# A change to a kernel

A Trainium2 kernel in raw Bass. Each change is traced through the code before it is run; then its result is given, and at the end why.

## The inputs

From the reference program:

~~~python
kernel_name = 'mk_conv_attn_hybrid_d2_conv_nchw384_r2_b14d8f'
~~~

The reference program's inputs, by name, type and shape:

~~~text
x: float32 [4, 192, 32, 32]
L0_conv_x_proj_weight: float32 [4, 38, 192]
L0_conv_dt_projs_weight: float32 [4, 192, 6]
L0_conv_dt_projs_bias: float32 [4, 192]
L0_conv_A_logs: float32 [768, 16]
L0_conv_Ds: float32 [768]
L0_conv_ln_weight: float32 [192]
L0_conv_ln_bias: float32 [192]
L1_attn_qkv_w: float32 [576, 192]
L1_attn_qkv_b: float32 [576]
L1_attn_proj_w: float32 [192, 192]
L1_attn_proj_b: float32 [192]
L1_attn_bias_table: float32 [19, 12]
L1_ffn_gate_w: float32 [192, 4]
L1_ffn_gate_b: float32 [4]
L1_ffn_w1: float32 [4, 192, 768]
L1_ffn_b1: float32 [4, 768]
L1_ffn_w2: float32 [4, 768, 192]
L1_ffn_b2: float32 [4, 192]
~~~

## The kernel

This version passes the check below. Parts that the changes do not touch are left out, as marked.

~~~python
from contextlib import ExitStack
import concourse.bass as bass
from concourse import mybir
F32 = mybir.dt.float32
BF16 = mybir.dt.bfloat16
ALU = mybir.AluOpType
ACT = mybir.ActivationFunctionType
AX = mybir.AxisListType
NB = 4
D = 192
HC = 96
HH = WW = 32
L = HH * WW
CH = 512
K = 4
N = 16
R = 6
GN_CH = 6
DD = 8
BLK = 32
NBLK = HC // BLK
SUB = BLK // DD
TILES = HC // DD
UNITS = 2 * K
HEADS = 12
DH = 16
QPART = 3
# ... lines 28 to 30 left out
START = 1
COL_DTB, COL_DS, COL_LNW, COL_LNB, COL_Q, COL_K, COL_PB = 0, 8, 16, 18, 20, 22, 24
NCOL = 26
class Own:
    def __init__(self, eng, sem):
        self.eng, self.sem, self.n = eng, sem, 0
    def __call__(self, ins):
        ins.then_inc(self.sem, 1)
        self.n += 1
        return ins
    def wait(self):
        self.eng.wait_ge(self.sem, self.n)
def prepare(nc, w, s):
# ... lines 44 to 51 stand in the diff
        wdt_rows = sb("wdt_rows", [HC, 2 * K, R])
        group = sb("group", [HC, HC])
        stats = sb("stats", [HC, 2 * NB, 2, 6])
# ... lines 55 to 58 left out
        shift = sb("shift_x", [HC, 2 * NB])
# ... lines 60 to 68 left out
        with nc.Block() as block:
            @block.sync
            def _(sp):
                for b in range(NB):
                    sp.dma_start(s.X[:, b, :, :], w.x[b].rearrange("(f p) h w -> p f (h w)", p=HC)).then_inc(x_in[b], 16)
# ... lines 74 to 96 left out
            def _(pool):
                pool.memset(s.eps5[:], 1e-5).then_inc(gp, 1)
                own = 1
# ... lines 100 to 105 left out
                step(pool.affine_select(out=s.ident[:], in_=s.ident[:], compare_op=ALU.not_equal, fill=1.0,
                                        base=0, pattern=[[-1, 128]], channel_multiplier=1))
# ... lines 108 to 110 left out
                step(pool.affine_select(out=g3, in_=g3, compare_op=ALU.is_ge, fill=0.0, base=0,
                                        pattern=[[-GN_CH, HC // GN_CH], [0, GN_CH]], channel_multiplier=1))
                pool.affine_select(out=g3, in_=g3, compare_op=ALU.is_ge, fill=0.0, base=GN_CH - 1,
                                   pattern=[[GN_CH, HC // GN_CH], [0, GN_CH]], channel_multiplier=-1).then_inc(masks, 1)
                pool.memset(s.average[:], 1.0 / D)
                step(pool.memset(s.ident_bf[:], 0.0))
                step(pool.affine_select(out=s.ident_bf[:], in_=s.ident_bf[:], compare_op=ALU.not_equal, fill=1.0,
                                        base=0, pattern=[[-1, 128]], channel_multiplier=1))
                step(pool.memset(s.sum_sel[:], 0.0))
                sel = s.sum_sel[:].rearrange("p (h c) -> p h c", c=32)
                step(pool.affine_select(out=sel, in_=sel, compare_op=ALU.not_equal, fill=1.0, base=-DH,
                                        pattern=[[-32, 4], [0, 32]], channel_multiplier=1))
                step(pool.memset(s.spread_sel[:], 0.0))
                v = s.spread_sel[:].rearrange("p s (d n) -> p s d n", d=DD)
                for part in range(QPART):
                    step(pool.affine_select(out=v, in_=v, compare_op=ALU.not_equal, fill=1.0, base=-BLK * part,
                                            pattern=[[-DD, SUB], [-1, DD], [0, N]], channel_multiplier=1))
                step(pool.memset(s.state_sel[:], 1.0))
                step(pool.affine_select(out=s.state_sel[:], in_=s.state_sel[:], compare_op=ALU.is_ge, fill=0.0, base=0,
# ... lines 130 to 136 stand in the diff
                pe.wait_ge(rows_in, 6 * 16)
                pe.transpose(ps[0:HC, 0, 0:NCOL], rows[:], s.ident[0:NCOL, 0:NCOL]).then_inc(pe_small, 1)
                pe.wait_ge(a_in, 16)
                pe.transpose(ps[:, 0, 32:32 + HC], a_rows[:], s.ident[0:HC, 0:HC]).then_inc(pe_small, 1)
# ... lines 141 to 160 left out
            def _(v):
                own = Own(v, dve)
# ... lines 163 to 190 left out
                own.wait()
                v.sem_inc(shift_ready, 1)
# ... lines 193 to 197 left out
                own.wait()
                for k in range(K):
                    for f in range(2):
# ... lines 201 to 203 left out
                        own(v.tensor_copy(s.w_xd[:, k % 2, f, 64 + BLK * r:64 + BLK * r + 2 * N], row[:, R:R + 2 * N]))
                v.wait_ge(aexp, 1)
                own(v.tensor_scalar(s.a_neg[:], a_exp[:], -1.0, None, ALU.mult))
                own.wait()
                own(v.tensor_reduce(s.d_sum[:], s.cols[:, COL_DS:COL_DS + 8].rearrange("p (k f) -> p f k", f=2),
                                    AX.X, ALU.add))
                own.wait()
                v.wait_ge(gp, 3)
                for f in range(2):
# ... lines 213 to 225 stand in the diff
        xd = sb("xd", [128, 2, L])
        dt = sb("dt", [HC, L])
        soft = sb("soft", [HC, L])
        dtu = sb("dtu", [HC, L])
        parts = sb("parts", [HC, QPART, L], BF16)
        stack = sb("stack", [HC, 2, NBLK, L], BF16)
        decay = sb("decay", [128, DR, L])
        rep = sb("rep", [128, L])
        hs = sb("hs", [128, HR, L])
        psU = ctx.enter_context(nc.psum_tensor("psU", [128, UR, CH], F32))
        psY = ctx.enter_context(nc.psum_tensor("psY", [128, 2, CH], F32))
        psP = ctx.enter_context(nc.psum_tensor("psP", [128, 2, CH], F32))
        landed = [sem(f"landed{i}") for i in range(DR)]
# ... lines 239 to 244 left out
        scan_done = sem("scan_done")
        hc_ready = sem("hc_ready")
# ... lines 247 to 250 left out
        exp_own, log_ready = sem("exp_own"), sem("log_ready")
        dt_ready, dt_stored = sem("dt_ready"), sem("dt_stored")
        dtu_ready, dtu_stored = sem("dtu_ready"), sem("dtu_stored")
# ... lines 254 to 259 stand in the diff
        def order(ui):
            f, p, r = ui // 4, ui // 2 % 2, ui % 2
            return f, p, r, p + 2 * r
        def rows_of(t):
            return BLK * (t % NBLK) + DD * (t // NBLK)
# ... lines 265 to 276 stand in the diff
                pe.sem_inc(scan_done, S0)
                pe.sem_inc(summed, SUM0 - 2)
                for first in (y_taken, hc_ready):
                    pe.sem_inc(first, START)
                def inputs(out, nb, p, c):
                    for h in range(2):
                        m = pe.matmul(out, s.w_xd[:, p, h, :], turned(s.X[:, nb, h, :], p)[:, 16 * c:16 * c + 16, :],
                                      start=(h == 0), stop=(h == 1))
                    m.then_inc(xd_proj, 1)
                def steps(nu, c):
                    f, p, r, k = order(nu)
                    pe.matmul(psP[0:HC, c, :], s.w_dt[BLK * r:BLK * r + R, p, HC * f:HC * f + HC],
                              xd[BLK * r:BLK * r + R, p, CH * c:CH * c + CH], start=True, stop=True).then_inc(z_proj, 1)
                def remainder(c, known, ready):
# ... lines 291 to 294 left out
                    m.then_inc(ready, 1)
                def skip(b, f, c):
                    pe.matmul(psY[0:HC, c, :], s.d_diag[:, f, :], s.X[:, b, f, CH * c:CH * c + CH], start=True, stop=False)
                def sum_states(n, ui, trip, c):
                    p = order(ui)[1]
                    if c == 0:
                        pe.wait_ge(hc_ready, n * TILES + (TILES + 3 * trip + 3 + START))
# ... lines 302 to 315 left out
                pe.wait_ge(dtu_ready, 1)
                pe.wait_ge(hi_ready, 1)
                for c in range(2):
                    remainder(c, 1, rest_ready)
                for c in range(2):
                    pe.wait_ge(mid_ready, c + 1)
                    remainder(c, 2, tail_ready)
# ... lines 323 to 330 stand in the diff
                        f, p, r, k = order(ui)
                        nb, nu = unit_ahead(b, ui)
                        pe.wait_ge(stacked[ui % 2], in_stack(b, ui))
                        for t in range(TILES):
                            gg, j = t // NBLK, t % NBLK
                            for c in range(2):
                                q = 2 * t + c
                                g = n * (2 * TILES) + q
                                pos = c if r == 0 else 1 - c
                                if t not in POOL_TILES:
                                    pe.wait_ge(scan_done, g + (S0 - UR + 1))
                                    pe.matmul(psU[:, q % UR, :], s.spread_sel[:, gg, :],
                                              stack[:, ui % 2, j, CH * pos:CH * pos + CH],
# ... lines 344 to 350 stand in the diff
                                        if ui in XD_UNITS:
                                            pe.wait_ge(xd_ready, b * 4 + (2 * XD_UNITS[ui] + 6))
                                        pe.wait_ge(dtu_ready, n + 2)
                                        pe.wait_ge(hi_ready, n + 2)
                                    remainder(c, 1, rest_ready)
                                if t == 7:
                                    pe.wait_ge(mid_ready, n * 2 + (c + 3))
                                    remainder(c, 2, tail_ready)
                                if t == 9:
                                    if c == 0:
                                        pe.wait_ge(xd_ready, nb * 4 + (2 * order(nu)[1] + 2))
                                    pe.wait_ge(lo_ready, n * 2 + (c + 3))
                                    steps(nu, c)
                                if t % 3 == 0:
                                    if t == 6 and ui % 4 == 0:
                                        if c == 0:
                                            pe.wait_ge(y_taken, b * 2 + (ui // 4 + 1 + START))
# ... lines 368 to 376 left out
            def _(act):
# ... lines 378 to 389 left out
                def part(i, n1, c, rest, ready):
# ... lines 391 to 413 left out
                with act.Fori(0, NB, 1) as b:
                    for ui in range(UNITS):
                        n = b * UNITS + ui
                        f, p, r, k = order(ui)
                        nb, nu = unit_ahead(b, ui)
                        for t in range(TILES):
                            col = k * (D // DD) + TILES * f + rows_of(t) // DD
                            to = at = decay[:, t % DR, :]
                            if t in POOL_TILES:
                                to = psU[:, 2 * t % UR:2 * t % UR + 2, :]
# ... lines 424 to 426 left out
                                act.wait_ge(scan_done, n * (2 * TILES) + (2 * t - 2 + S0))
                            act.wait_ge(landed[t % DR], n * (16 * TILES // DR) + (16 * (t // DR) + 16))
                            nc.scalar.activation(to, at, ACT.Exp,
                                                 scale=s.a_neg[:, col:col + 1]).then_inc(decay_ready, 1)
                            if t == 2 and ui in XD_UNITS:
# ... lines 432 to 439 stand in the diff
                                take(b if ui else (b + (NB - 1)) % NB, 1 - f, n * SUB)
                            if t == 6:
                                for c in range(2):
                                    part(1, n + 1, c, rest_ready, mid_ready)
                            if t == 8:
                                for c in range(2):
                                    part(2, n + 1, c, tail_ready, lo_ready)
                            if t == 10:
                                act.wait_ge(dtu_ready, n + 2)
# ... lines 449 to 455 left out
            def _(pool):
                pool.memset(hs[:], 0.0).then_inc(hc_ready, TILES)
                with pool.Fori(0, NB, 1) as b:
                    for ui in range(UNITS):
                        n = b * UNITS + ui
                        f, p, r, k = order(ui)
                        slot = 2 * p + r
                        nb, nu = unit_ahead(b, ui)
                        nf, np_ = order(nu)[0:2]
                        pool.wait_ge(bc_landed[slot], b * 32 + 32)
                        for t in range(TILES):
# ... lines 467 to 469 left out
                            pool.tensor_tensor(h, h, bc[:, slot, 1, :], ALU.mult).then_inc(hc_ready, 1)
                            if t + 3 in POOL_TILES:
                                i = POOL_TILES.index(t + 3)
                                pool.wait_ge(rep_landed, n * (16 * len(POOL_TILES)) + (16 * i + 16))
                                pool.tensor_tensor(rep[:], rep[:], bc[:, slot, 0, :], ALU.mult).then_inc(rep_ready, 1)
# ... lines 475 to 477 left out
                            if t == 11:
                                pool.wait_ge(tail_ready, n * 2 + 4)
                                pool.wait_ge(dtu_stored, n * 32 + 64)
                                pool.wait_ge(dt_ready, n + 3)
# ... lines 482 to 488 stand in the diff
                    f, p, r, k = order(ui)
                    t = q // 2
# ... lines 491 to 498 left out
                    v.tensor_tensor(u, u, bc[:, 2 * p + r, 0, CH * pos:CH * pos + CH], ALU.mult).then_inc(dbu_ready, 1)
                for n1 in range(2):
# ... lines 501 to 506 left out
                    v.tensor_tensor(dtu[:], dt[:], s.X[:, 0, 0, :], ALU.mult).then_inc(dtu_ready, 1)
                with v.Fori(0, NB, 1) as b:
                    for ui in range(UNITS):
# ... lines 510 to 512 left out
                        for q in range(2 * TILES):
# ... lines 514 to 539 left out
                            v.tensor_tensor_scan(h, da, du, init, ALU.mult, ALU.add).then_inc(scan_done, 1)
            @block.sync
            def _(sp):
                def keep_dt(slot):
                    sp.dma_start(s.dt_dram[slot], dt[:]).then_inc(dt_stored, 16)
                def keep_dtu(slot):
                    first = rows_of(POOL_TILES[0])
                    step = rows_of(POOL_TILES[1]) - first
                    src = dtu[first:first + DD, :]
                    sp.dma_start(s.dtu_dram[slot, 0], src).then_inc(dtu_stored, 16)
                    sp.dma_start(s.dtu_dram[slot, 1], dtu[first + step:first + step + DD, :]).then_inc(dtu_stored, 16)
                def keep_xd(p):
                    sp.dma_start(s.bc_dram[p], xd[64:128, p, :]).then_inc(xd_stored, 16)
                def load_dt(slot, t):
                    d = rows_of(t)
                    src = s.dt_dram[slot, d:d + DD, :].unsqueeze(1).broadcast_to([DD, N, L])
                    sp.dma_start(decay[:, t % DR, :], src).then_inc(landed[t % DR], 16)
# ... lines 557 to 572 stand in the diff
                sp.wait_ge(xd_stored, 32)
                load_bc(0)
                sp.wait_ge(dt_ready, 1)
                keep_dt(0)
                sp.wait_ge(dtu_ready, 1)
                keep_dtu(0)
                sp.wait_ge(dt_stored, 16)
                for t in range(DR):
# ... lines 581 to 589 stand in the diff
                    for ui in range(UNITS):
                        n = b * UNITS + ui
                        sp.wait_ge(dt_ready, n + 2)
                        keep_dt((ui + 1) % 4)
                        for t in range(TILES):
                            if t == TILES - DR:
                                sp.wait_ge(dt_stored, n * 16 + 32)
                                sp.sem_inc(rows_kept, 1)
                            sp.wait_ge(scan_done, n * (2 * TILES) + (2 * t + 2 + S0))
                            if t + DR < TILES:
                                load_dt(ui % 4, t + DR)
                            else:
                                load_dt((ui + 1) % 4, t + DR - TILES)
                            if t == POOL_TILES[0]:
                                load_rep(ui % 2, 1)
                            if t == 1:
                                sp.wait_ge(dtu_ready, n + 2)
# ... lines 607 to 625 stand in the diff
                            if t == POOL_TILES[1]:
                                sp.wait_ge(dtu_stored, n * 32 + 64)
                                load_rep((ui + 1) % 2, 0)
                for i in range(DR):
# ... lines 630 to 636 stand in the diff
    with ExitStack() as ctx:
        def sb(name, shape, dt=F32):
            return ctx.enter_context(nc.sbuf_tensor(tag + name, shape, dt))
        def sem(name):
            return ctx.enter_context(nc.semaphore(tag + name))
# ... lines 642 to 644 left out
        ps_mean = ctx.enter_context(nc.psum_tensor(tag + "ps_mean", [HC, 2, CH], F32))
# ... lines 646 to 651 left out
        def part(t, i, f):
            return t[:, i // 2, f, CH * (i % 2):CH * (i % 2) + CH]
        more = after(ctx, sb, sem, normed) if after else {}
# ... lines 655 to 733 left out
        cleared = sem("cleared")
# ... lines 735 to 756 left out
def qkv(nc, w, s):
    with ExitStack() as ctx:
        def sb(name, shape, dt=F32):
            return ctx.enter_context(nc.sbuf_tensor(name, shape, dt))
        def sem(name):
            return ctx.enter_context(nc.semaphore(name))
# ... lines 763 to 768 left out
        SLOTS = 3
        val = sb("val", [HC, SLOTS, L])
        rest = sb("qrest", [HC, SLOTS, L])
# ... lines 772 to 777 stand in the diff
        ps_v = ctx.enter_context(nc.psum_tensor("ps_v", [128, VRING, CH], F32))
        ps_mean = ctx.enter_context(nc.psum_tensor("ps_mean", [HC, CH], F32))
        ps_var = ctx.enter_context(nc.psum_tensor("ps_var", [HC, CH], F32))
# ... lines 781 to 784 left out
            sem("w_in"), sem("vb_in"), sem("p_in"), sem("tab_ext"), sem("tab_in"), sem("last_in"))
        pool_ready, w_turned, w_taken, q_proj, q_taken, v_proj, v_taken = (
# ... lines 787 to 792 stand in the diff
        squared, log_ready, dev_ready = sem("squared"), sem("log_ready"), sem("dev_ready")
        stored = [sem(f"stored{i}") for i in range(SLOTS)]
# ... lines 795 to 797 left out
        def norm_step(i, first, second):
# ... lines 799 to 801 left out
        with nc.Block() as block:
            @block.sync
            def _(sp):
                sp.dma_start(w_rows[:], w.qkvw.rearrange("(m p) d -> p m d", p=HC)).then_inc(w_in, 16)
                sp.dma_start(vb[:], w.qkvb[2 * D:3 * D].rearrange("(o d) -> o d", o=1).broadcast_to([128, D])).then_inc(vb_in, 16)
# ... lines 807 to 809 left out
                sp.dma_start(last_row[:], w.table[18:19, :].broadcast_to([19, HEADS])).then_inc(last_in, 16)
                sp.wait_ge(tab_ext, 32)
                win = bass.AP(s.ext[:, :].tensor, 0, [[HEADS, 19], [1, 19 * HEADS]])
                sp.dma_start(hankel[:].rearrange("p e h -> p (e h)"), win).then_inc(tab_in, 16)
                for i in range(NQ):
                    b, qk, f = i // 4, i // 2 % 2, i % 2
                    sp.wait_ge(lo_ready, i + 1)
# ... lines 817 to 824 stand in the diff
                    if c >= 2:
                        pool.wait_ge(mean_ready, c - 1)
# ... lines 827 to 831 left out
                    pool.tensor_tensor(q[:, 0, :], q[:, 0, :], q[:, 1, :], ALU.add).then_inc(sq_ready, 1)
                for stage in (add_halves, add_squares):
# ... lines 834 to 848 stand in the diff
                def mean(c):
                    pe.wait_ge(both_ready, c + 1)
                    if c:
# ... lines 852 to 892 left out
                for g in range(3):
                    for f in range(2):
                        t = pe.transpose(ps_w[:, g, HC * f:HC * f + HC],
# ... lines 896 to 902 stand in the diff
                def square(c):
                    act.wait_ge(centred, c + 1)
# ... lines 905 to 940 left out
            def _(v):
# ... lines 942 to 964 left out
                for i in range(NQ + 1):
                    if i < NQ:
# ... lines 967 to 973 left out
                        v.wait_ge(hi_ready, i + 1)
                        if i >= SLOTS:
                            v.wait_ge(mid_ready, i - SLOTS + 1)
                        v.tensor_tensor(rest[:, i % SLOTS, :], val[:, i % SLOTS, :], parts[:, i % SLOTS, 0, :],
                                        ALU.subtract).then_inc(rest_ready, 1)
                    if i:
                        v.wait_ge(mid_ready, i)
                        v.tensor_tensor(parts[:, (i - 1) % SLOTS, 2, :], rest[:, (i - 1) % SLOTS, :],
                                        parts[:, (i - 1) % SLOTS, 1, :],
                                        ALU.subtract).then_inc(lo_ready, 1)
                v.wait_ge(p_in, 16)
                v.wait_ge(pool_ready, 1)
                for f in range(2):
                    v.tensor_copy(p_pad[:, f, :, :, 0:DH].rearrange("p g j c -> p (g j) c"),
                                  p_rows[:, f, :].rearrange("p (g c) -> p g c", c=DH))
                    t = v.tensor_copy(p_pad[:, f, 0, 0, DH:DH + 1], s.cols[:, COL_PB + f:COL_PB + f + 1])
# ... lines 990 to 1001 stand in the diff
        def sb(name, shape, dt=F32):
            return ctx.enter_context(nc.sbuf_tensor(name, shape, dt))
        def sem(name):
            return ctx.enter_context(nc.semaphore(name))
        Q_PARTS, K_PARTS = [0, 0, 1, 1, 0, 2], [0, 1, 0, 1, 2, 0]
        KQ = DH * len(Q_PARTS)
        KM = KQ + QPART
        NHG = 3
        GH = 4
        KT = L // 128
        HALF = 2 * NHG * KT
        MAXES = GH * KT * 2
# ... lines 1014 to 1021 left out
        P = sb("P", [128, 2, GH, CH])
        v_now = sb("v_now", [128, KT, HEADS, 32])
# ... lines 1024 to 1026 left out
        R = 3
        ps1 = ctx.enter_context(nc.psum_tensor("ps1", [128, R, CH], F32))
        ps2 = ctx.enter_context(nc.psum_tensor("ps2", [128, R, CH], F32))
        assert NHG * MAXES % R == 0 and HALF * GH % R == 0
        psO = ctx.enter_context(nc.psum_tensor("psO", [128, CH], F32))
# ... lines 1032 to 1037 left out
        exp_done = sem("exp_done")
        pv_done = sem("pv_done")
        o_taken = sem("o_taken")
        misc_ready = sem("misc_ready")
        misc_taken = sem("misc_taken")
        own = sem("own_at")
# ... lines 1044 to 1064 left out
        with nc.Block() as block:
# ... lines 1066 to 1098 left out
            def _(sp):
# ... lines 1100 to 1115 left out
                with sp.Fori(0, NB, 1) as b:
                    for hg in range(NHG):
                        sp.wait_ge(misc_taken, b * MISC + (3 * hg + 2))
                        maxima(b * NHG + (hg + 1), (hg + 1) % NHG)
                        sp.wait_ge(s2_ready, (b * HALF + (hg + 1) * 2 * KT) * GH)
# ... lines 1121 to 1124 left out
            def _(pe):
                pe.sem_inc(max_done, R - 1)
                pe.sem_inc(exp_done, R)
                pe.sem_inc(pv_done, 1 + START)
                pe.sem_inc(on_ready, 1 + START)
                pe.sem_inc(o_taken, START)
                def first_scores(u, i, hg):
                    head, qt, c = u // (2 * KT), u // 2 % KT, u % 2
                    pe.wait_ge(max_done, i * MAXES + u)
                    corner = qt == 0 and c == 1
                    bank = (hg * MAXES + u) % R
# ... lines 1136 to 1142 stand in the diff
                    pe.wait_ge(exp_done, sl * GH + (head + 1))
                    bank = (((2 * hg + qc) * KT + kt) * GH + head) % R
                    corner = qc == 0 and kt == KT - 1
# ... lines 1146 to 1166 stand in the diff
                                 s.ident_bf[:]).then_inc(misc_ready, 1)
                def spread_sums(use, half, hb):
                    pe.wait_ge(o_taken, half + 1 + START)
                    pe.wait_ge(misc_taken, use)
                    pe.matmul(psM[:, :], s.sum_sel[:], o_raw[:, hb, :], start=True, stop=True).then_inc(misc_ready, 1)
                def project(b, x):
                    c, f = x // 2, x % 2
                    pe.wait_ge(misc_taken, b * MISC + (1 + PROJ[x]))
                    pe.wait_ge(on_ready, b * (2 * NHG) + (2 * NHG + c) + START)
# ... lines 1176 to 1186 left out
                def half_of(b, hg, qc, before):
                    half = b * (2 * NHG) + (2 * hg + qc)
                    nb, nhg, ni = step_ahead(b, hg, 1 + qc)
                    if qc == 0:
                        pe.wait_ge(nm_in, (b * NHG + (hg + 1)) * 16)
                        pe.wait_ge(v_set, b * NHG + (hg + 1))
                    else:
                        pe.wait_ge(stack_in[nhg], (nb + 1) * (2 * len(Q_PARTS) * 16))
                    for kt in range(KT):
                        sl = half * KT + kt
                        if kt:
                            late = (sl - 1, hg, kt - 1, half)
                        else:
                            late = (sl - 1, before[1], KT - 1, half - 1) if before else None
                        for x in range(GH):
# ... lines 1202 to 1209 stand in the diff
                            else:
                                spread_sums(before[0] * MISC + (1 + LAST_SUMS), half - 1, 1)
                        if kt == 1 and qc == 1:
                            pe.wait_ge(nmp_ready, b * NHG + (hg + 2))
                            turn_maxima(b * MISC + (1 + 3 * hg))
                        if kt >= 6 and hg == NHG - 1 and qc == 1:
                            project(b, kt - 6)
                        if kt >= 6 and hg == 0 and qc == 0 and before:
                            project(before[0], kt - 4)
                def halves(b, later):
                    for d, hg, qc in later:
                        half_of(b + d if d else b, hg, qc, (b, NHG - 1) if d else (b, hg - (1 - qc)))
                half_of(0, 0, 0, None)
                with pe.Fori(0, NB - 1, 1) as b:
# ... lines 1224 to 1231 stand in the diff
            @block.scalar
            def _(act):
                def read_sums(half, qc):
                    act.wait_ge(pv_done, half * KT + (KT + 1) + START)
                    act.wait_ge(on_ready, half + START)
                    nc.scalar.copy(o_raw[:, qc, :], psO[:, :]).then_inc(o_taken, 1)
                def log_sums(use, half):
                    act.wait_ge(misc_ready, use + 1)
                    act.wait_ge(on_ready, half + 1 + START)
# ... lines 1241 to 1245 left out
                def half_of(b, hg, qc, before):
                    half = b * (2 * NHG) + (2 * hg + qc)
# ... lines 1248 to 1250 left out
                    for kt in range(KT):
                        sl = half * KT + kt
                        act.wait_ge(pv_done, sl + START)
                        for head in range(GH):
                            act.wait_ge(s2_ready, sl * GH + (head + 1))
                            bank = (((2 * hg + qc) * KT + kt) * GH + head) % R
# ... lines 1257 to 1270 left out
                half = NB * 2 * NHG - 1
# ... lines 1272 to 1275 left out
            def _(v):
# ... lines 1277 to 1299 left out
                def half_of(b, hg, qc, before):
                    half = b * (2 * NHG) + (2 * hg + qc)
                    nb, nhg, ni = step_ahead(b, hg, 1 + qc)
# ... lines 1303 to 1328 left out
        cleared = sem("cleared")
# ... lines 1330 to 1349 left out
def experts(nc, w, s):
    with ExitStack() as ctx:
        def sb(name, shape, dt=F32):
            return ctx.enter_context(nc.sbuf_tensor(name, shape, dt))
        def sem(name):
            return ctx.enter_context(nc.semaphore(name))
# ... lines 1356 to 1371 left out
        b1_turned, logits, logits_taken, logits_turned, own, gates_ready = (
            sem("b1_turned"), sem("logits"), sem("logits_taken"), sem("logits_turned"), sem("own_ex"),
            sem("gates_ready"))
# ... lines 1375 to 1380 left out
        turned = sem("turned")
        summed = sem("res_ready")
        stored = [sem(f"res_out{c}") for c in range(2)]
# ... lines 1384 to 1526 left out
def program(nc, ins, out):
# ... lines 1528 to 1531 left out
    with ExitStack() as ctx:
        def sb(name, shape, dt=F32):
            return ctx.enter_context(nc.sbuf_tensor(name, shape, dt))
        s = Views()
        s.Y = sb("Y", [HC, NB, 2, L])
        s.cols = sb("cols", [HC, NCOL])
        s.ident = sb("ident", [128, 128])
# ... lines 1539 to 1541 left out
        s.one = sb("one", [128, 1])
        s.eps5 = sb("eps5", [128, 1])
        s.qk_dram = nc.dram_tensor("qk_parts", (NB, 2, QPART, D, L), BF16, kind="Internal").ap()
# ... lines 1545 to 1556 stand in the diff
            s.d_diag = sb2("d_diag", [HC, 2, HC])
            s.minus_bf = sb2("minus_bf", [HC, HC], BF16)
            s.a_neg = sb2("a_neg", [128, HC])
            s.spread_sel = sb2("spread_sel", [HC, SUB, 128], BF16)
            s.state_sel = sb2("state_sel", [128, SUB, BLK])
            prepare(nc, w, s)
            scan(nc, w, s)
        with ExitStack() as c2:
# ... lines 1565 to 1573 stand in the diff
                conv_out(nc, w, s)
            with nc.sbuf_tensor("Zq", [HC, NB, 2, L], F32) as z:
                s.Z = z
                qkv(nc, w, s)
            attention(nc, w, s)
        with ExitStack() as c2:
            def sb2(name, shape, dt=F32):
                return c2.enter_context(nc.sbuf_tensor(name, shape, dt))
# ... lines 1582 to 1595 left out
def kernel(**inputs):
# ... lines 1597 to 1602 left out
    for name in _INS:
        a = _np.ascontiguousarray(inputs[name])
        arrays[f"in_{name}_dram"] = a
        args.append(nc.dram_tensor(f"in_{name}_dram", a.shape, _mybir.dt.from_np(a.dtype), kind="ExternalInput").ap())
# ... lines 1607 to 1611 left out
~~~

## The check

Each version is built for the chip and then run in the instruction-level simulator with its race detector on. The run must end, and the outputs must be finite and agree with the reference within bounds. A version can fail by a data race, a semaphore race, a deadlock, NaN or inf, wrong values, a read of memory that it has not written, or a refusal by the build. The simulator fills memory that was never written with NaN and refuses most reads of bytes that still belong to an earlier tile.

## Change 1, to the kernel above

~~~diff
--- before.py
+++ after.py
@@ -44,8 +44,10 @@
     with ExitStack() as ctx:
         def sb(name, shape, dt=F32):
             return ctx.enter_context(nc.sbuf_tensor(name, shape, dt))
+        sems = []
         def sem(name):
-            return ctx.enter_context(nc.semaphore(name))
+            sems.append(nc.alloc_semaphore(name))
+            return sems[-1]
         rows = sb("rows", [NCOL, HC])
         a_rows = sb("a_rows", [HC, 128])
         wx = sb("wx", [R + 2 * N, K, D])
@@ -130,7 +132,6 @@
                                         pattern=[[N * DD, SUB], [-N, BLK]], channel_multiplier=1))
                 pool.affine_select(out=s.state_sel[:], in_=s.state_sel[:], compare_op=ALU.is_ge, fill=0.0, base=N - 1,
                                    pattern=[[-N * DD, SUB], [N, BLK]], channel_multiplier=-1).then_inc(masks, 1)
-                pool.memset(s.X[:, NB, :, :], 0.0)
             @block.tensor
             def _(pe):
                 pe.wait_ge(gp, 3)
@@ -213,13 +214,15 @@
                     own(v.tensor_scalar(s.d_diag[:, f, :], s.ident[0:HC, 0:HC], s.d_sum[:, f:f + 1], None, ALU.mult))
                 own(v.tensor_scalar(s.minus_bf[:], s.ident[0:HC, 0:HC], -1.0, None, ALU.mult))
                 own.wait()
+        nc.clear_and_free_semaphores(sems)
+        nc.all_engine_barrier()
 def scan(nc, w, s):
     with ExitStack() as ctx:
         def sb(name, shape, dt=F32):
             return ctx.enter_context(nc.sbuf_tensor(name, shape, dt))
         def sem(name):
             return ctx.enter_context(nc.semaphore(name))
-        HR, DR, UR = 8, 4, 4
+        HR, DR, UR = 8, 6, 4
         POOL_TILES = (5, 11)
         U_TILES = TILES - len(POOL_TILES)
         bc = sb("bc", [128, 4, 2, L])
@@ -254,6 +257,7 @@
         hi_ready, mid_ready, lo_ready = sem("hi_ready"), sem("mid_ready"), sem("lo_ready")
         rest_ready, tail_ready = sem("rest_ready"), sem("tail_ready")
         stacked = [sem(f"stacked{p}") for p in range(2)]
+        hm_stored, lo_stored = sem("hm_stored"), sem("lo_stored")
         dtu_begun, rows_kept = sem("dtu_begun"), sem("rows_kept")
         S0 = UR + START
         SUM0 = 4
@@ -265,12 +269,13 @@
         def turned(ap, p):
             return ap.rearrange("p (h w) -> p w h", h=HH) if p else ap.rearrange("p (h w) -> p h w", h=HH)
         def unit_ahead(b, ui):
-            return b + (ui + 2) // UNITS, (ui + 2) % UNITS
+            return b + 1 if ui + 2 >= UNITS else b, (ui + 2) % UNITS
         def in_stack(b, ui):
-            return (b * (UNITS // 2) + (ui // 2 + 1)) * (16 * QPART * NBLK)
+            return (b * (UNITS // 2) + (ui // 2 + 1)) * STACK_INC
         def spreads_before(t):
             return 2 * (t - sum(1 for x in POOL_TILES if x < t))
         XD_UNITS = {4: 0, 6: 1}
+        STACK_INC = 16 * QPART
         with nc.Block() as block:
             @block.tensor
             def _(pe):
@@ -323,8 +328,11 @@
                 pe.wait_ge(lo_ready, 2)
                 for c in range(2):
                     steps(1, c)
+                pe.wait_ge(hc_ready, TILES + START)
                 for c in range(2):
-                    skip(NB, 0, c)
+                    for j in range(NBLK):
+                        pe.matmul(psY[BLK * j:BLK * j + BLK, c, :], s.state_sel[:, 0, :], hs[:, j, CH * c:CH * c + CH],
+                                  start=True, stop=False)
                 with pe.Fori(0, NB, 1) as b:
                     for ui in range(UNITS):
                         n = b * UNITS + ui
@@ -344,7 +352,7 @@
                                               start=True, stop=True).then_inc(dtu_spread, 1)
                                 if t == 1 and ui in XD_UNITS:
                                     pe.wait_ge(z_taken, n * 2 + 4)
-                                    inputs(psP[:, c, :], b + 1, XD_UNITS[ui], c)
+                                    inputs(psP[:, c, :], (b + 1) % NB, XD_UNITS[ui], c)
                                 if t == 5:
                                     if c == 0:
                                         pe.wait_ge(z_taken, n * 2 + 4)
@@ -432,8 +440,9 @@
                                 for c in range(2):
                                     act.wait_ge(xd_proj, b * 4 + (2 * XD_UNITS[ui] + c + 5))
                                     nc.scalar.copy(xd[:, XD_UNITS[ui], CH * c:CH * c + CH], psP[:, c, :]).then_inc(xd_ready, 1)
-                            if t == 3:
-                                act.wait_ge(stacked[ui % 2], in_stack(b, ui))
+                            if t == 4:
+                                act.wait_ge(hm_stored, n * 16 + 16)
+                                act.wait_ge(lo_stored, n * 16 + 16)
                                 act.wait_ge(dtu_ready, n + 2)
                                 nc.scalar.copy(parts[:, 0, :], dtu[:]).then_inc(hi_ready, 1)
                             if t == 4 and ui % 4 == 0:
@@ -482,7 +491,7 @@
                                 pool.sem_inc(dtu_begun, 1)
                                 pool.tensor_tensor(dtu[:].rearrange("p (a e) -> p a e", a=HH),
                                                    dt[:].rearrange("p (a e) -> p a e", a=HH),
-                                                   turned(s.X[:, nb, nf, :], np_), ALU.mult).then_inc(dtu_ready, 1)
+                                                   turned(s.X[:, b if nb is b else (b + 1) % NB, nf, :], np_), ALU.mult).then_inc(dtu_ready, 1)
             @block.vector
             def _(v):
                 def product(n, ui, q, b):
@@ -557,16 +566,19 @@
                 def load_rep(slot, i):
                     src = s.dtu_dram[slot, i].unsqueeze(1).broadcast_to([DD, N, L])
                     sp.dma_start(rep[:], src).then_inc(rep_landed, 16)
-                def load_bc(slot):
+                def load_bc(slot, which=(0, 1)):
                     p, r = slot // 2, slot % 2
-                    for i in range(2):
+                    for i in which:
                         at = BLK * r + N * i
                         src = s.bc_dram[p, at:at + N, :].unsqueeze(0).broadcast_to([DD, N, L])
                         sp.dma_start(bc[:, slot, i, :], src).then_inc(bc_landed[slot], 16)
-                def stack_up(part, slot):
-                    for j in range(NBLK):
-                        sp.dma_start(stack[BLK * part:BLK * part + BLK, slot, j, :],
-                                     parts[BLK * j:BLK * j + BLK, part, :]).then_inc(stacked[slot], 16)
+                def keep_parts(slot, first, n, stored):
+                    sp.dma_start(s.parts_dram[slot, first:first + n].rearrange("a p l -> p a l"),
+                                 parts[:, first:first + n, :]).then_inc(stored, 16)
+                def stack_up(slot):
+                    for part in range(QPART):
+                        sp.dma_start(stack[BLK * part:BLK * part + BLK, slot, :, :],
+                                     s.parts_dram[slot, part].rearrange("(j r) l -> r j l", j=NBLK)).then_inc(stacked[slot], 16)
                 for p in range(2):
                     sp.wait_ge(xd_ready, 2 * p + 2)
                     keep_xd(p)
@@ -581,9 +593,14 @@
                     load_dt(0, t)
                 sp.wait_ge(dtu_stored, 32)
                 load_rep(0, 0)
-                for part, (ready, n) in enumerate(((hi_ready, 1), (mid_ready, 2), (lo_ready, 2))):
-                    sp.wait_ge(ready, n)
-                    stack_up(part, 0)
+                sp.wait_ge(hi_ready, 1)
+                sp.wait_ge(mid_ready, 2)
+                keep_parts(0, 0, 2, hm_stored)
+                sp.wait_ge(lo_ready, 2)
+                keep_parts(0, 2, 1, lo_stored)
+                sp.wait_ge(hm_stored, 16)
+                sp.wait_ge(lo_stored, 16)
+                stack_up(0)
                 load_bc(1)
                 load_bc(2)
                 with sp.Fori(0, NB, 1) as b:
@@ -607,19 +624,23 @@
                                 keep_dtu((ui + 1) % 2)
                             if t == 2 and ui in (5, 6, 7, 0):
                                 sp.wait_ge(hc_ready, n * TILES + (TILES + START))
-                                load_bc((ui - 5) % UNITS)
-                            if t == 3:
-                                sp.wait_ge(hi_ready, n + 2)
-                                stack_up(0, (ui + 1) % 2)
+                                load_bc((ui - 5) % UNITS, (0,))
+                            if t == 4 and ui in (5, 6, 7, 0):
+                                load_bc((ui - 5) % UNITS, (1,))
                             if t == 4 and ui in XD_UNITS:
                                 sp.wait_ge(xd_ready, b * 4 + (2 * XD_UNITS[ui] + 6))
                                 keep_xd(XD_UNITS[ui])
                             if t == 5:
                                 sp.wait_ge(mid_ready, n * 2 + 4)
-                                stack_up(1, (ui + 1) % 2)
+                                keep_parts((ui + 1) % 2, 0, 2, hm_stored)
+                            if t == 6:
+                                sp.wait_ge(lo_ready, n * 2 + 4)
+                                keep_parts((ui + 1) % 2, 2, 1, lo_stored)
                             if t == 7:
-                                sp.wait_ge(lo_ready, n * 2 + 4)
-                                stack_up(2, (ui + 1) % 2)
+                                sp.wait_ge(hm_stored, n * 16 + 32)
+                                sp.sem_inc(rows_kept, 1)
+                                sp.wait_ge(lo_stored, n * 16 + 32)
+                                stack_up((ui + 1) % 2)
                             if t == 10 and ui in XD_UNITS:
                                 sp.wait_ge(xd_stored, b * 32 + (16 * XD_UNITS[ui] + 48))
                                 sp.sem_inc(rows_kept, 1)
@@ -630,7 +651,7 @@
                     sp.wait_ge(landed[i], NB * UNITS * (16 * TILES // DR) + 16)
                 for i in range(3):
                     sp.wait_ge(bc_landed[i], NB * 32 + 32)
-                sp.wait_ge(stacked[0], (NB * UNITS // 2 + 1) * (16 * QPART * NBLK))
+                sp.wait_ge(stacked[0], (NB * UNITS // 2 + 1) * STACK_INC)
                 sp.wait_ge(rep_landed, NB * UNITS * (16 * len(POOL_TILES)) + 16)
                 sp.wait_ge(dtu_stored, NB * UNITS * 32 + 32)
 def layer_norm(nc, s, src, dst, tag, after=None):
@@ -772,6 +793,9 @@
         parts = sb("qparts", [HC, SLOTS, QPART, L], BF16)
         hankel = sb("hankel", [19, 19, HEADS])
         last_row = sb("last_row", [19, HEADS])
+        corners = sb("corners", [19, 2, HEADS, 19])
+        pick = sb("pick", [19, 2, 128], BF16)
+        corner_parts = sb("corner_parts", [19, 2, QPART, HEADS, 19], BF16)
         RING = 4
         ps_w = ctx.enter_context(nc.psum_tensor("ps_w", [128, RING, CH], F32))
         VRING = 2
@@ -787,6 +811,8 @@
             sem("pool_ready"), sem("w_turned"), sem("w_taken"), sem("q_proj"), sem("q_taken"), sem("v_proj"), sem("v_taken"))
         own_v, hi_ready, rest_ready, mid_ready, lo_ready, padded, corner, corner_turned = (
             sem("own_v"), sem("qhi"), sem("qrestr"), sem("qmid"), sem("qlo"), sem("padded"), sem("corner"), sem("corner_turned"))
+        corner_own = sem("corner_own")
+        corner_split, corner_in = sem("corner_split"), sem("corner_in")
         both_ready, sq_ready = sem("both_ready"), sem("sq_ready")
         mean_ready, var_ready = sem("mean_ready"), sem("var_ready")
         centred, normed = sem("centred"), sem("normed")
@@ -817,8 +843,17 @@
                     sp.wait_ge(mid_ready, i + 1)
                     sp.dma_start(s.qk_dram[b, qk, :, HC * f:HC * f + HC, :].rearrange("a p l -> p a l"),
                                  parts[:, i % SLOTS, :, :]).then_inc(stored[i % SLOTS], 16)
+                sp.wait_ge(pool_ready, 4)
+                for i, rows in enumerate((s.first_rows, s.last_rows)):
+                    for part in range(QPART):
+                        sp.dma_start(rows[19 * part:19 * part + 19, :], pick[:, i, :]).then_inc(corner_in, 16)
+                sp.wait_ge(corner_split, 1)
+                for i, stack in enumerate((s.corner_q, s.corner_k)):
+                    for part in range(QPART):
+                        sp.dma_start(stack[19 * part:19 * part + 19, :, :], corner_parts[:, i, part, :, :]).then_inc(corner_in, 16)
                 for i in range(SLOTS):
                     sp.wait_ge(stored[i], 16 * len(range(i, NQ, SLOTS)))
+                sp.wait_ge(corner_in, 4 * QPART * 16)
             @block.gpsimd
             def _(pool):
                 def add_halves(c):
@@ -834,15 +869,16 @@
                     for c in range(2):
                         stage(c)
                 pool.memset(p_pad[:], 0.0).then_inc(pool_ready, 1)
-                pool.memset(s.shift[:], 0.0).then_inc(pool_ready, 1)
+                pool.memset(pick[:], 0.0).then_inc(pool_ready, 1)
                 pool.wait_ge(pool_ready, 2)
-                pool.affine_select(out=s.shift[:], in_=s.shift[:], compare_op=ALU.not_equal, fill=1.0, base=128 - 19,
-                                   pattern=[[-1, 128]], channel_multiplier=1).then_inc(pool_ready, 1)
+                for i, base in enumerate((0, 128 - 19)):
+                    pool.affine_select(out=pick[:, i, :], in_=pick[:, i, :], compare_op=ALU.not_equal, fill=1.0, base=base,
+                                       pattern=[[-1, 128]], channel_multiplier=1).then_inc(pool_ready, 1)
                 for c in range(2, 2 * NB):
                     add_halves(c)
                     add_squares(c)
                 pool.wait_ge(corner, 2)
-                pool.affine_select(out=s.corner_q[:], in_=s.corner_q[:], compare_op=ALU.is_ge, fill=0.0, base=0,
+                pool.affine_select(out=corners[:, 0, :, :], in_=corners[:, 0, :, :], compare_op=ALU.is_ge, fill=0.0, base=0,
                                    pattern=[[0, HEADS], [1, 19]], channel_multiplier=-1).then_inc(corner, 1)
             @block.tensor
             def _(pe):
@@ -896,7 +932,7 @@
                                          p_pad[:, f, g, :, :].rearrange("p j c -> p (j c)"), s.ident[0:HC, 0:HC])
                 pe.wait_ge(corner, 3)
                 for h in range(HEADS):
-                    t = pe.transpose(ps_w[0:19, 3, 19 * h:19 * h + 19], s.corner_q[:, h, :], s.ident[0:19, 0:19])
+                    t = pe.transpose(ps_w[0:19, 3, 19 * h:19 * h + 19], corners[:, 0, h, :], s.ident[0:19, 0:19])
                 t.then_inc(corner_turned, 1)
             @block.scalar
             def _(act):
@@ -990,12 +1026,23 @@
                 t.then_inc(padded, 1)
                 v.wait_ge(tab_in, 16)
                 v.wait_ge(last_in, 16)
-                v.tensor_copy(s.corner_q[:], hankel[:].rearrange("p e h -> p h e")[:, :, ::-1]).then_inc(corner, 1)
+                v.tensor_copy(corners[:, 0, :, :], hankel[:].rearrange("p e h -> p h e")[:, :, ::-1]).then_inc(corner, 1)
                 v.wait_ge(corner, 1)
-                v.tensor_tensor(s.corner_q[:], s.corner_q[:], last_row[:].unsqueeze(2).broadcast_to([19, HEADS, 19]),
+                v.tensor_tensor(corners[:, 0, :, :], corners[:, 0, :, :], last_row[:].unsqueeze(2).broadcast_to([19, HEADS, 19]),
                                 ALU.subtract).then_inc(corner, 1)
                 v.wait_ge(corner_turned, 1)
-                v.tensor_copy(s.corner_k[:].rearrange("p h j -> p (h j)"), ps_w[0:19, 3, 0:19 * HEADS])
+                own = Own(v, corner_own)
+                own(v.tensor_copy(corners[:, 1, :, :].rearrange("p h j -> p (h j)"), ps_w[0:19, 3, 0:19 * HEADS]))
+                own.wait()
+                for part in range(QPART):
+                    m = v.tensor_copy(corner_parts[:, :, part, :, :], corners[:])
+                    if part == QPART - 1:
+                        m.then_inc(corner_split, 1)
+                    else:
+                        own(m)
+                        own.wait()
+                        own(v.tensor_tensor(corners[:], corners[:], corner_parts[:, :, part, :, :], ALU.subtract))
+                        own.wait()
                 v.tensor_copy(s.w_proj[:], ps_w[:, 0:3, 0:D])
 def attention(nc, w, s):
     with ExitStack() as ctx:
@@ -1136,7 +1183,7 @@
                     m = pe.matmul(ps1[:, bank, :], qs[0:KQ, hg, head, 128 * qt:128 * qt + 128],
                                   ks[0:KQ, hg, head, CH * c:CH * c + CH], start=True, stop=not corner)
                     if corner:
-                        m = pe.matmul(ps1[:, bank, CH - 19:CH], s.ident[0:19, :], s.corner_q[:, GH * hg + head, :],
+                        m = pe.matmul(ps1[:, bank, CH - 19:CH], s.first_rows[:], s.corner_q[:, GH * hg + head, :],
                                       start=False, stop=True)
                     m.then_inc(s1_ready, 1)
                 def second_scores(sl, hg, qc, kt, head):
@@ -1146,21 +1193,17 @@
                     m = pe.matmul(ps2[:, bank, :], ks[0:KM, hg, head, 128 * kt:128 * kt + 128],
                                   qs[0:KM, hg, head, CH * qc:CH * qc + CH], start=True, stop=not corner)
                     if corner:
-                        m = pe.matmul(ps2[:, bank, 0:19], s.shift[:], s.corner_k[:, GH * hg + head, :],
+                        m = pe.matmul(ps2[:, bank, 0:19], s.last_rows[:], s.corner_k[:, GH * hg + head, :],
                                       start=False, stop=True)
                     m.then_inc(s2_ready, 1)
-                def values(part, sl, hg, kt, half):
-                    if part == 0:
-                        pe.wait_ge(exp_done, sl * GH + (GH + R))
-                        if kt == 0:
-                            pe.wait_ge(o_taken, half + START)
-                    cols = slice(CH // 2 * part, CH // 2 * (part + 1))
+                def values(sl, hg, kt, half):
+                    pe.wait_ge(exp_done, sl * GH + (GH + R))
+                    if kt == 0:
+                        pe.wait_ge(o_taken, half + START)
                     for head in range(GH):
-                        m = pe.matmul(psO[32 * head:32 * head + 32, cols], v_now[:, kt, GH * hg + head, :],
-                                      P[:, kt % 2, head, cols], start=(kt == 0 and part == 0),
-                                      stop=(kt == KT - 1 and part == 1))
-                    if part == 1:
-                        m.then_inc(pv_done, 1)
+                        m = pe.matmul(psO[32 * head:32 * head + 32, :], v_now[:, kt, GH * hg + head, :],
+                                      P[:, kt % 2, head, :], start=(kt == 0), stop=(kt == KT - 1))
+                    m.then_inc(pv_done, 1)
                 def turn_maxima(use):
                     pe.wait_ge(misc_taken, use)
                     pe.transpose(psM[0:QPART * 32, 0:64].bitcast(BF16), nmp[:].rearrange("p a r -> p (a r)"),
@@ -1202,8 +1245,8 @@
                             for u in ahead(qc, kt, before)[x]:
                                 first_scores(u, ni, nhg)
                             second_scores(sl, hg, qc, kt, x)
-                            if late and x in (1, 2):
-                                values(x - 1, *late)
+                            if late and x == 2:
+                                values(*late)
                         if kt == 2 and before:
                             if hg or qc:
                                 spread_sums(in_psM(b, hg, qc), half - 1, 1 - qc)
@@ -1224,8 +1267,7 @@
                     halves(b, LATER)
                 halves(NB - 1, LATER[:-1])
                 half = NB * 2 * NHG - 1
-                for part in range(2):
-                    values(part, half * KT + KT - 1, NHG - 1, KT - 1, half)
+                values(half * KT + KT - 1, NHG - 1, KT - 1, half)
                 spread_sums((NB - 1) * MISC + (1 + LAST_SUMS), half, 1)
                 project(NB - 1, 2)
                 project(NB - 1, 3)
@@ -1545,12 +1587,13 @@
         s.dt_dram = nc.dram_tensor("dt_rows", (4, HC, L), F32, kind="Internal").ap()
         s.dtu_dram = nc.dram_tensor("dtu_rows", (2, 2, DD, L), F32, kind="Internal").ap()
         s.bc_dram = nc.dram_tensor("bc_rows", (2, 2 * BLK, L), F32, kind="Internal").ap()
+        s.parts_dram = nc.dram_tensor("dtu_parts", (2, QPART, HC, L), BF16, kind="Internal").ap()
         s.nm_dram = nc.dram_tensor("max_parts", (QPART * 32, 128), BF16, kind="Internal").ap()
         s.ext = nc.dram_tensor("table_twice", (37, HEADS), F32, kind="Internal").ap()
         with ExitStack() as c2:
             def sb2(name, shape, dt=F32):
                 return c2.enter_context(nc.sbuf_tensor(name, shape, dt))
-            s.X = sb2("X", [HC, NB + 1, 2, L])
+            s.X = sb2("X", [HC, NB, 2, L])
             s.d_sum = sb2("d_sum", [HC, 2])
             s.w_xd = sb2("w_xd", [HC, 2, 2, 128])
             s.w_dt = sb2("w_dt", [BLK + R, 2, D])
@@ -1565,9 +1608,10 @@
             def sb2(name, shape, dt=F32):
                 return c2.enter_context(nc.sbuf_tensor(name, shape, dt))
             s.w_proj = sb2("w_proj", [128, 3, D])
-            s.corner_q = sb2("corner_q", [19, HEADS, 19])
-            s.corner_k = sb2("corner_k", [19, HEADS, 19])
-            s.shift = sb2("shift", [19, 128])
+            s.corner_q = sb2("corner_q", [QPART * 19, HEADS, 19], BF16)
+            s.corner_k = sb2("corner_k", [QPART * 19, HEADS, 19], BF16)
+            s.first_rows = sb2("first_rows", [QPART * 19, 128], BF16)
+            s.last_rows = sb2("last_rows", [QPART * 19, 128], BF16)
             s.V = sb2("V", [128, NB, 8, HEADS, 32])
             with nc.sbuf_tensor("Z", [HC, NB, 2, L], F32) as z, nc.sbuf_tensor("raw", [HC, NB, 2, L], F32) as raw:
                 s.Z, s.raw = z, raw
~~~

### Trace

1. Hunks in order.
- `prepare`: `sem` uses `nc.alloc_semaphore`; `clear_and_free_semaphores(sems)` and a barrier come after the Block. The memset of `s.X[:, NB]` goes.
- `scan`: DR 4→6 (`decay`, `landed`). New `hm_stored`, `lo_stored`. `unit_ahead` returns `b` itself; `in_stack` uses STACK_INC=48.
- PE: the opening `skip(NB,0,c)` becomes matmuls of `state_sel` with `hs` into `psY`; `inputs` takes `(b+1)%NB`.
- ACT: the hi copy moves from t=3 to t=4 with new waits. Pool: the X index wraps.
- SP: `load_bc` is split over t=2 and t=4; parts go through `parts_dram` at t=5,6,7; one more `rows_kept` increment; new final wait.
- `qkv`: `corners`, `pick`, `corner_parts`, `corner_own`, `corner_split`, `corner_in`; corner tables become 57-row bf16 stacks.
- `attention`: corner matmuls in bf16; `values` merged to 512 columns.
- `program`: `parts_dram`, smaller X, new corner tensors.

2. Does `prepare` clear a semaphore still in use? The clear follows the Block, after the final `own.wait()` of the vector engine, and a barrier follows before `scan`. Whether every DMA increment was awaited lies partly in omitted lines. The printed `rows_in` and `a_in` waits are for full counts. Nothing printed passes these semaphores to `scan`. No fault is visible, though some uncertainty stays.

3. SBUF in `scan`: `decay` grows by 2·4096 = 8192 bytes per partition; X loses one batch, 2·1024·4 = 8192. The net is zero.

4. Who still reads X[NB]? At b=3, ui=4 or 6, `inputs` takes (3+1)%4=0. Pool at ui=6,7 has nb=b+1, not the object `b`, so it indexes (b+1)%NB=0; at ui<6 `nb is b` holds. Those results are for units that never run, and finite. The prologue uses X[:,0,0]. Modulo on the loop value already appears in `(b + (NB - 1)) % NB`.

5. Opening of `psY`: j=0..2 write partitions 0, 32, 64, each 32 wide, 512 fp32 columns, one bank, start=True. Stationary `state_sel[:,0,:]` is [128,32] fp32, moving `hs[:,j,512]` is fp32: legal. The product is zero because `hs` was memset. The wait is 12+1=13: PE gave START itself earlier, the memset gives 12, and pool's next increment needs a scan, which needs PE spreads issued later. Only the memset can meet it.

6. Can DVE overwrite `hs[:,0]` while PE reads it? Scan 0 needs the product of `psU`, filled by a spread matmul inside the PE loop. The Trainium skill (TensorE page) says matmuls start and complete in program order, so `dtu_spread` comes after the `hs` reads. Ordered.

7. DR=6. Per unit each `landed[i]` gets 2·16=32; ACT waits n·32+16·(t//6)+16. n=0: t=0 waits 16, t=6 waits 32; n=1, t=0 waits 48. The loads are the prologue, then unit 0 at t=0 (tile 6) and t=6 (next tile 0), so the counts match. Slot (t+6)%6 is t%6, reloaded only after scans of tile t. `dt_stored` is awaited at t=6, n·16+32, exactly before the first load of the next slot. The final 32·32+16 agrees.

8. Parts. `hm_stored`: 16 after the prologue, 32 after unit 0. ACT at n=0, t=4 waits 16; SP at t=7 waits 32; ACT at n=1 waits 32; n=31 waits 512 on ACT and 528 on SP. `lo_stored` is the same. ACT thus overwrites parts 0, 1, 2 (t=4, 6, 8) only after their stores landed. SP reads part 0 after `mid_ready`; mid follows `rest_ready`, which PE gives after `hi_ready`. PE's last reads of unit n-1 are covered by `tail_ready`, taken by ACT at t=8.

9. DRAM and stack. Stores [96,2,L] and [96,1,L] match `parts_dram[slot, first:first+n]` turned. Reading `(j r) l -> r j l` gives [32,3,L], equal to `stack[32 rows, slot]`. The DMA page warns that a queue does not order dependent DMAs; both full completion waits precede `stack_up`. Reuse of a slot two units later follows PE's wait on `stacked` and then SP's `scan_done`. Counts: unit 0 slot 0: 48; unit 2: 96; unit 31 slot 1: 16·48; the end for slot 0: 17·48, from the prologue plus sixteen odd units.

10. Does the earlier lo wait deadlock? SP at t=6 waits for ACT's t=8 part 2. ACT needs tile 8, loaded at SP t=2, and `tail_ready` from PE t=7, which needs ACT t=6. DVE needs tiles 7 and 8, already loaded; the rep for tile 11 was issued at t=5, and tiles 9 to 11 at t=3 to 5. SP at t=5 needs mid from ACT t=6 and PE t=5, whose hi comes from ACT t=4. ACT's waits there concern unit n-1. No cycle.

11. `rows_kept` gains an increment. No printed wait uses it; any wait would be in omitted lines, so nothing follows from it.

12. `load_bc`: at t=2 the wait n·12+13 shows pool finished unit n-1, covering reads of half 1; half 0's products fed the same scans. The second DMA at t=4 needs no more. Each slot still gains 32 per b. At ui=6, t=4 it reads `bc_dram[0]` while `keep_xd(1)` writes `bc_dram[1]`: disjoint.

13. `qkv` pool: increments 1, 2, then two selects give 4; SP waits 4. Diagonals are i=p and i=109+p, as ident and shift had. `corner_in` gets 6+6 DMAs, 192 = 4·3·16.

14. DVE split: the copy of `ps_w` into `corners[:,1]` is waited; `corners[:,0]` from pool is ordered through `corner`=3, PE, `corner_turned`. Each copy and subtract of parts 0 and 1 is followed by `own.wait()`, a semaphore wait, which the DVE page names as one cure for a same-engine read-after-write. The third copy increments `corner_split`, and parts 0 and 1 completed earlier. Shapes [19,2,12,19] agree; PSUM is only read. Three bf16 parts carry the fp32 value nearly whole.

15. Space in `qkv`: 1824+512+2736 added, 912 saved in the outer tensors: +4160 bytes. Omitted tensors prevent a total. The visible large ones (Y 32, V 48, Zq 32, slots 42 KiB) make 154 KiB, leaving room for the unseen.

16. Attention corners: K=57, both operands bf16 from partition 0, output [128,19] accumulated in a bank just started by a bf16 matmul. The sum over parts places the table in rows 0..18 or 109..127. Written and awaited (192) before `qkv` ends.

17. `values`: four quadrants, each 512 columns with its own start at kt=0. At x=2 the wait sl·4+7 equals what `second_scores` of the next slot, head 2, already needed. `pv_done` comes once per slot as before, with the last matmul. Argument tuples have four entries in both calls.

18. Weighing: no fault was met. The riskiest new access is SP's read of `parts_dram` in `stack_up`, closed by `sp.wait_ge(lo_stored, n * 16 + 32)` beside the `hm_stored` wait. What remains is the unseen `qkv` space, the `rows_kept` waits and the clear in `prepare`. The forecast is a pass.

Verdict before the run: it passes the check (chance of passing: 82 in 100).

### Result

The version passed the check. It also gave the right result on a Trainium2 chip.

## Why change 1 passed

A near version failed with a semaphore race:

~~~text
SemaphoreRace: PE (I-260) increments semaphore 115:scan_done from 0 to 5 but is not ordered after Pool (I-256), which cleared it: on hardware the increment may land before that and be discarded.
~~~

From that version to this one:

~~~diff
--- before.py
+++ after.py
@@ -216,4 +216,5 @@
                 own.wait()
         nc.clear_and_free_semaphores(sems)
+        nc.all_engine_barrier()
 def scan(nc, w, s):
     with ExitStack() as ctx:
~~~

The place that the near version shows to be exposed to a race is the hand-over from `prepare` to `scan`. `prepare` now takes its semaphores with `nc.alloc_semaphore` and gives them back through `nc.clear_and_free_semaphores(sems)`. A freed number can then be issued again to a semaphore of `scan`. One of PE's opening instructions there is `pe.sem_inc(scan_done, S0)`, where S0 = UR + START = 4 + 1 = 5.

The near version lacks only `nc.all_engine_barrier()` after the clear. Its message names the pair exactly: PE (I-260) raises semaphore 115, `scan_done`, from 0 to 5, and nothing orders this after Pool (I-256), which cleared it. Engines run their own streams, so PE need not wait for Pool. If the clear lands after the increment, the 5 is lost, and waits on `scan_done` that count on this head start come up short.

The barrier makes every engine wait until Pool's clear is done before any instruction of `scan`, so the increment follows the clear. The rule, that an increment which is to follow a clear of the same semaphore must be ordered after that clear, comes from the message. That 115 was one of the numbers freed by `prepare` is the likely reading; the message gives only the number, its new name and the clear. The version with the barrier passed the check and was right on the chip. The near version on the chip is not run.

The trace in hindsight. Step 2 decided it, but only in part. It noted that "a barrier follows before `scan`", yet asked only whether a cleared semaphore was still in use, and never followed the freed numbers into `pe.sem_inc(scan_done, S0)`. Step 18 named "SP's read of `parts_dram`" as the riskiest new access, a judgement that no run here tests, and listed the clear in `prepare` only among what remained; the near version shows that the clear against PE's increment of 5 is a real risk, closed by the barrier. Steps 2, 11 and 15 rested partly on left-out lines: the full count of `rows_in`, the waits on `rows_kept`, and the unseen tensors of `qkv`. The result settles those doubts for this version: no race or deadlock was reported, and the build found room.

To carry over. Where a change clears and frees semaphores between two phases, take the first increments of the next phase on every engine and find what orders them after the clear, such as the barrier here, since a freed number may return under a new name.
